# A change to a kernel

A Trainium2 kernel in Tile for eight cores. Each change is traced through the code before it is run; then its result is given, and at the end why.

## The inputs

From the reference program:

~~~python
kernel_name = 'mk_xattn_ffn_d1_seqx_r8_8a40aa'
~~~

The reference program's inputs, by name, type and shape, before any split over the cores:

~~~text
x: bfloat16 [4, 256, 128]
ctx_768: bfloat16 [4, 256, 96]
L0_xattn_q_w: bfloat16 [128, 128]
L0_xattn_q_b: bfloat16 [128]
L0_xattn_kv_w: bfloat16 [96, 256]
L0_xattn_kv_b: bfloat16 [256]
L0_xattn_proj_w: bfloat16 [128, 128]
L0_xattn_proj_b: bfloat16 [128]
L0_ffn_ln1_w: bfloat16 [128]
L0_ffn_ln2_w: bfloat16 [128]
L0_ffn_Wq: bfloat16 [128, 128]
L0_ffn_bq: bfloat16 [128]
L0_ffn_Wk: bfloat16 [128, 32]
L0_ffn_bk: bfloat16 [32]
L0_ffn_Wv: bfloat16 [128, 32]
L0_ffn_bv: bfloat16 [32]
L0_ffn_qn_w: bfloat16 [8]
L0_ffn_kn_w: bfloat16 [8]
L0_ffn_Wg: bfloat16 [8, 8]
L0_ffn_bg: bfloat16 [8]
L0_ffn_Wo: bfloat16 [128, 128]
L0_ffn_bo: bfloat16 [128]
L0_ffn_Wr: bfloat16 [128, 8]
L0_ffn_br: bfloat16 [8]
L0_ffn_W1: bfloat16 [8, 128, 512]
L0_ffn_b1: bfloat16 [8, 512]
L0_ffn_W2: bfloat16 [8, 256, 128]
L0_ffn_b2: bfloat16 [8, 128]
~~~

## The kernel

This version passes the check below.

~~~python
import numpy as np
import concourse.bass as bass
from concourse import mybir
F32 = mybir.dt.float32
BF = mybir.dt.bfloat16
HF = mybir.dt.float16
U32 = mybir.dt.uint32
I32 = mybir.dt.int32
AF = mybir.ActivationFunctionType
OP = mybir.AluOpType
AX = mybir.AxisListType
NEG = -1.0e30
QC, KC = 6.25, 8.0
SHIFT = 64.0
SC = 8.0 ** -0.5
def input_shard_spec():
    ab = ("core_a", "core_b")
    return {"x": (ab, "hbm", None), "ctx_768": (ab, None, None)}
def _core_table():
    inv = 1.0 / 10000.0 ** (np.arange(0, 8, 2, dtype=np.float32) / 8)
    t = np.arange(256, dtype=np.float32)
    f = t[:, None] * inv[None, :].astype(np.float32)
    c, s = np.cos(f), np.sin(f)
    tab = np.zeros((8, 128, 20), np.float32)
    for r in range(8):
        h = r % 2
        cc, ss = c[h * 128:(h + 1) * 128], s[h * 128:(h + 1) * 128]
        tab[r, :, 0:4] = cc
        tab[r, :, 4:8] = cc
        tab[r, :, 8:12] = -ss
        tab[r, :, 12:16] = ss
        tab[r, :, 16] = float(h)
    return tab.reshape(8 * 128, 20)
def _small_pack():
    p = np.arange(128)
    jm = ((p[:, None] // 8) % 4 == np.arange(4)[None, :]).astype(np.float32)
    iota = np.tile(np.arange(1, 9, dtype=np.float32), (128, 1))
    return np.concatenate([jm, iota], axis=1)
def _big_pack():
    p = np.arange(128)
    causal = np.where(p[:, None] <= p[None, :], 0.0, NEG).astype(np.float32)
    block = (p[:, None] // 8 == p[None, :] // 8).astype(np.float32)
    e8 = np.zeros((128, 128), np.float32)
    e8[:8] = (np.arange(8)[:, None] == p[None, :] % 8)
    return np.concatenate([causal, block, e8], axis=1)
def kernel(tc, ins, outs):
    nc = tc.nc
    with tc.sbuf_pool(name="sb", bufs=1) as sb, tc.psum_pool(name="ps", bufs=1) as ps:
        with tc.manual_schedule():
            small_d = nc.inline_tensor(_small_pack(), name="csmall")
            big_d = nc.inline_tensor(_big_pack(), name="cbig")
            core_d = nc.inline_tensor(_core_table(), name="ctab")
            tiles = _load(nc, sb, ins, (small_d, big_d, core_d))
            bad = _build(tc, nc, sb, ps, ins, outs, tiles, False)
            flag = nc.values_load(bad[0:1, 0:1], min_val=0, max_val=1 << 20, skip_runtime_bounds_check_because="a count of at most 8 * 128 * 32 head rows")
            with tc.If(flag > 0):
                _build(tc, nc, sb, ps, ins, outs, tiles, True)
def _load(nc, sb, ins, tables):
    W = lambda k: ins["L0_xattn_" + k]
    G = lambda k: ins["L0_ffn_" + k]
    row = lambda ap: ap[:].unsqueeze(0)
    col = lambda ap: ap[:].unsqueeze(1)
    dve, act, pool = nc.vector, nc.scalar, nc.gpsimd
    small_d, big_d, core_d = tables
    def T(shape, dt, name):
        return sb.tile(shape, dt, name=name)
    sp = nc.sync.dma_start
    x_sb = T([128, 128], BF, "x_sb")
    sp(out=x_sb[:], in_=ins["x"][:, :, :].rearrange("b n c -> (b n) c"))
    ctx_sb = T([128, 2, 96], BF, "ctx_sb")
    act.dma_start(out=ctx_sb[:], in_=ins["ctx_768"][:, :, :].rearrange("b (p k) c -> p (b k) c", k=2))
    act.preload_act_table_set("natural_log_exp_and_others")
    wkv = T([97, 256], BF, "wkv")
    sp(out=wkv[0:96, :], in_=W("kv_w")[:, :])
    cs = T([128, 12], F32, "cs")
    sp(out=cs[:], in_=small_d[:, :])
    wq = T([128, 128], BF, "wq")
    sp(out=wq[:], in_=W("q_w")[:, :])
    zz = T([128, 128], HF, "zz")
    dve.memset(zz[:], 0.0)
    rows = T([128, 384], BF, "rows")
    dve.memset(rows[:], 0.0)
    wp = T([128, 128], BF, "wp")
    sp(out=wp[:], in_=W("proj_w")[:, :])
    sp(out=rows[0:1, 0:128], in_=row(W("proj_b")))
    wqkv = T([128, 192], BF, "wqkv")
    sp(out=wqkv[:, 0:128], in_=G("Wq")[:, :])
    sp(out=wqkv[:, 128:160], in_=G("Wk")[:, :])
    sp(out=wqkv[:, 160:192], in_=G("Wv")[:, :])
    ln1c = T([128, 1], BF, "ln1c")
    sp(out=ln1c[:], in_=col(G("ln1_w")))
    qkn = T([128, 2, 8], BF, "qkn")
    sp(out=qkn[:, 0, :], in_=row(G("qn_w")).to_broadcast([128, 8]))
    sp(out=qkn[:, 1, :], in_=row(G("kn_w")).to_broadcast([128, 8]))
    core = T([128, 20], F32, "core")
    w1 = T([128, 8, 512], BF, "w1")
    w1v = G("W1")[:, :, :].rearrange("e d f -> d e f")
    w2 = T([128, 2, 8, 128], BF, "w2")
    sp(out=w1[:, 0:4, :], in_=w1v[:, 0:4, :])
    bB = T([128, 192], BF, "bB")
    sp(out=bB[:, 0:128], in_=row(G("bq")).to_broadcast([128, 128]))
    sp(out=bB[:, 128:160], in_=row(G("bk")).to_broadcast([128, 32]))
    sp(out=bB[:, 160:192], in_=row(G("bv")).to_broadcast([128, 32]))
    cb = T([128, 384], F32, "cb")
    sp(out=cb[:], in_=big_d[:, :])
    sp(out=w1[:, 4:8, :], in_=w1v[:, 4:8, :])
    wg = T([128, 9], BF, "wg")
    dve.memset(wg[:], 0.0)
    sp(out=wg[0:8, 0:8], in_=G("Wg")[:, :])
    sp(out=wg[0:8, 8:9], in_=col(G("bg")))
    wo = T([128, 128], BF, "wo")
    sp(out=wo[:], in_=G("Wo")[:, :])
    sp(out=rows[0:1, 128:256], in_=row(G("bo")))
    ln2c = T([128, 1], BF, "ln2c")
    sp(out=ln2c[:], in_=col(G("ln2_w")))
    wr = T([128, 8], BF, "wr")
    sp(out=wr[:], in_=G("Wr")[:, :])
    brB = T([128, 8], BF, "brB")
    sp(out=brB[:], in_=row(G("br")).to_broadcast([128, 8]))
    b1 = T([128, 512], BF, "b1")
    dve.memset(b1[:], 0.0)
    sp(out=b1[0:8, :], in_=G("b1")[:, :])
    b2 = T([128, 128], BF, "b2")
    dve.memset(b2[:], 0.0)
    sp(out=b2[0:8, :], in_=G("b2")[:, :])
    idb = T([128, 128], BF, "idb")
    idh = T([128, 128], HF, "idh")
    idf = T([128, 128], F32, "idf")
    oneh = T([128, 128], HF, "oneh")
    onef = T([128, 128], BF, "onef")
    pool.memset(onef[:], 1.0)
    pool.affine_select(idb[:], onef[:], pattern=[[-1, 128]], compare_op=OP.is_equal, fill=0.0, base=0, channel_multiplier=1)
    pool.dma_start(out=wkv[96:97, :], in_=row(W("kv_b")))
    pool.dma_start(out=rows[0:1, 256:384], in_=row(W("q_b")))
    ctxT = T([97, 256], BF, "ctxT")
    pool.memset(ctxT[96:97, :], 1.0)
    pool.tensor_copy(idh[:], idb[:])
    oh = T([128, 128], HF, "oh")
    pool.memset(oh[:, 8:128], 0.0)
    half = T([128, 1], F32, "half")
    pool.memset(half[:], -0.5)
    pool.tensor_copy(idf[:], idb[:])
    vA = T([128, 2, 16, 9], HF, "vA")
    pool.memset(vA[:], 1.0)
    vB = T([128, 2, 4, 9], HF, "vB")
    pool.memset(vB[:], 1.0)
    kz = T([128, 2, 4, 32], HF, "kz")
    pool.memset(kz[:], 0.0)
    qh = T([128, 152], HF, "qh")
    pool.memset(qh[:, 128:152], 0.0)
    pool.memset(oneh[:], 1.0)
    pid = pool.partition_id()
    pool.dma_start(out=core[:], in_=core_d[bass.ds(pid * 128, 128), :])
    return (x_sb, ctx_sb, wkv, cs, wq, rows, wp, wqkv, ln1c, qkn, core, w1, w2, bB, cb, wg, wo, ln2c, wr, brB,
            b1, b2, idb, idh, idf, oneh, onef, zz, ctxT, oh, half, vA, vB, kz, qh)
def _build(tc, nc, sb, ps, ins, outs, tiles, safe):
    out = outs[0]
    G = lambda k: ins["L0_ffn_" + k]
    mm, tr = nc.tensor.matmul, nc.tensor.transpose
    dve, act, pool = nc.vector, nc.scalar, nc.gpsimd
    def T(shape, dt, name):
        return sb.tile(shape, dt, name=name + ("_s" if safe else ""))
    def PS(shape, dt, name, tag):
        return ps.tile(shape, dt, name=name, tag=tag, bufs=1)
    def PSS(name):
        return ps.tile([128, 2, 512], F32, name=name, tag="S", bufs=2)
    (x_sb, ctx_sb, wkv, cs, wq, rows, wp, wqkv, ln1c, qkn, core, w1, w2, bB, cb, wg, wo, ln2c, wr, brB, b1, b2,
     idb, idh, idf, oneh, onef, zz, ctxT, oh, half, vA, vB, kz, qh) = tiles
    ones4 = onef[:].unsqueeze(1).to_broadcast([128, 4, 128])
    one4 = ones4[0:1]
    def warm(ap, n, own=False, width=2):
        for _ in range(0 if safe else n):
            mm(ap, zz[:], ones4[:, 0:width, :], start=own, stop=own)
    jm = cs[:, 0:4]
    iota1 = cs[:, 4:12]
    def rsq(src, n, name, scale, eps):
        a = T([128, n], F32, name + "_a")
        act.activation(a[:], src, AF.Ln, scale=scale, bias=eps)
        r = T([128, n], F32, name + "_r")
        act.activation(r[:], a[:], AF.Exp, scale=-0.5)
        return r
    st0 = T([128, 6], F32, "st0")
    dve.bn_stats(st0[:], x_sb[:])
    mv0 = T([128, 2], F32, "mv0")
    dve.bn_aggr(mv0[:], st0[:])
    p_w = PSS("p_w0")
    warm(p_w[:, 0, :], 4, True, 4)
    warm(p_w[:, 0, 0:256], 1, True)
    p_ct = PS([96, 256], BF, "p_ct", "m0")
    for k in range(2):
        tr(p_ct[:, k * 128:(k + 1) * 128], ctx_sb[:, k, :], idb[:])
    dve.tensor_copy(ctxT[0:96, :], p_ct[:])
    r0 = rsq(mv0[:, 1:2], 1, "r0", 1.0, 1e-5)
    xl = T([128, 128], HF, "xl")
    dve.tensor_scalar(xl[:], x_sb[:], mv0[:, 0:1], r0[:], OP.subtract, OP.mult)
    xc = T([128, 128], F32, "xc")
    pool.tensor_scalar(xc[:], x_sb[:], mv0[:, 0:1], None, OP.subtract)
    warm(p_w[:, 0, 0:256], 2, True)
    p_kA = [PS([128, 128], F32, f"p_kA{k}", f"o{k}") for k in range(2)]
    for k in range(2):
        mm(p_kA[k][:], wkv[:, 0:128], ctxT[:, k * 128:(k + 1) * 128], start=True, stop=True)
    p_q = PS([128, 128], F32, "p_q", "m0")
    mm(p_q[:], rows[:, 256:384], onef[:], start=True, stop=False)
    p_xT = PS([128, 128], HF, "p_xT", "m1")
    warm(p_w[:, 0, 0:256], 1, True)
    tr(p_xT[:], xl[:], idh[:])
    warm(p_w[:, 0, 0:256], 2, True)
    kM = T([128, 2, 4, 128], HF, "kM")
    kc = T([128, 2, 128], HF, "kc")
    def clamp(dst, src, c):
        if safe:
            dve.tensor_copy(dst, src)
        else:
            dve.tensor_scalar(dst, src, -c, c, OP.max, OP.min)
    def kmask(k, j, eng):
        if eng is act:
            act.activation(kM[:, k, j, :], kc[:, k, :], AF.Copy, scale=jm[:, j:j + 1])
        else:
            dve.tensor_scalar(kM[:, k, j, :], kc[:, k, :], jm[:, j:j + 1], None, OP.mult)
    for k in range(2):
        clamp(kc[:, k, :], p_kA[k][:], KC)
    xlT = T([128, 128], HF, "xlT")
    dve.tensor_copy(xlT[:], p_xT[:])
    kmask(0, 1, act)
    kmask(0, 3, act)
    kmask(0, 0, dve)
    mm(p_q[:], wq[:], xlT[:], start=False, stop=True)
    kmask(0, 2, dve)
    qT = T([128, 128], HF, "qT")
    clamp(qT[:], p_q[:], QC)
    for j in range(4):
        kmask(1, j, dve)
    p_v = PS([128, 2, 128], F32, "p_v", "m1")
    for k in range(2):
        mm(p_v[:, k, :], ctxT[:, k * 128:(k + 1) * 128], wkv[:, 128:256], start=True, stop=True)
    dve.tensor_copy(vA[:, :, :, 0:8], p_v[:].rearrange("p k (h d) -> p k h d", d=8))
    pidv = dve.partition_id()
    slot = bass.ds((pidv // 2) * 2, 1)
    P1 = T([128, 2, 16, 128], BF, "P1")
    p_ow = [PS([128, 512], F32, f"p_o{a}", f"o{a}") for a in range(2)]
    p_o = [t[:, 0:72].rearrange("p (h d) -> p h d", d=9) for t in p_ow]
    rl = T([128, 16], F32, "rl")
    o1 = T([128, 16, 8], HF, "o1")
    def true_max(name, heads):
        nmx = T([128, 16], F32, name + "_n")
        for h in range(16):
            p_tok = PS([128, 2, 128], F32, f"{name}_t{h}", "o1")
            heads(h, p_tok)
            m2_ = T([128, 2], F32, f"{name}_m{h}")
            dve.tensor_reduce(m2_[:], p_tok[:], AX.X, OP.max)
            if name == "max2":
                dve.tensor_tensor(m2_[:, 1:2], m2_[:, 1:2], sb2[:], OP.add)
            dve.tensor_tensor(nmx[:, h:h + 1], m2_[:, 0:1], m2_[:, 1:2], OP.max)
        dve.tensor_scalar(nmx[:], nmx[:], -1.0, None, OP.mult)
        p_mT = PS([16, 128], F32, name + "_p", "o1")
        mm(p_mT[:], nmx[:], idf[:], start=True, stop=True)
        mT = T([128, 128], F32, name + "_T")
        dve.memset(mT[:], 0.0)
        dve.tensor_copy(mT[0:16, :], p_mT[:])
        spread = T([128, 16, 128], F32, name + "_s")
        pool.affine_select(spread[:], mT[:].unsqueeze(1).to_broadcast([128, 16, 128]), pattern=[[-1, 16], [0, 128]], compare_op=OP.is_equal, fill=0.0, base=0, channel_multiplier=1)
        return spread
    if safe:
        sb2 = T([128, 1], F32, "sb2")
        pool.tensor_scalar(sb2[:], core[:, 16:17], 1.0, 1.0e30, OP.subtract, OP.mult)
        onesf = T([128, 128], F32, "onesf")
        pool.memset(onesf[:], 1.0)
        def heads1(h, p_tok):
            sl = slice(32 * (h // 4), 32 * (h // 4) + 32)
            for k in range(2):
                mm(p_tok[:, k, :], qT[sl, :], kM[sl, k, h % 4, :], start=True, stop=True)
        max1 = true_max("max1", heads1)
    def s1(k, gp):
        p_s = PSS(f"s{gp}{k}")
        for j in range(4):
            for gg in range(2):
                g = 2 * gp + gg
                sl = slice(32 * g, 32 * g + 32)
                mm(p_s[:, gg, j * 128:(j + 1) * 128], kM[sl, k, j, :], qT[sl, :], start=True, stop=not safe)
                if safe:
                    mm(p_s[:, gg, j * 128:(j + 1) * 128], onesf[:], max1[:, 4 * g + j, :], start=False, stop=True)
        act.activation(P1[:, k, 8 * gp:8 * gp + 8, :].rearrange("p h n -> p (h n)"), p_s[:].rearrange("p a f -> p (a f)"), AF.Exp, scale=SC, bias=0.0 if safe else -SHIFT)
    def pv(po, P, V, k, gp):
        for h in range(8):
            mm(po[gp][:, h, :], P[:, k, 8 * gp + h, :], V(k, 8 * gp + h), start=False, stop=(k == 1 and h == 7))
    def norm_heads(po, r, o, gp):
        a = 8 * gp
        dve.reciprocal(r[:, a:a + 8], po[gp][:, :, 8])
        dve.tensor_tensor(o[:, a:a + 8, :], po[gp][:, :, 0:8], r[:, a:a + 8].unsqueeze(2).to_broadcast([128, 8, 8]), OP.mult)
    def opened(w):
        mm(w[:, 0:256], zz[:], ones4[:, 0:2, :], start=True, stop=False)
    v1 = lambda k, h: vA[:, k, h, :]
    s1(0, 0)
    s1(0, 1)
    opened(p_ow[1])
    w1a = p_ow[1][:, 0:256]
    warm(w1a, 2)
    p_x1 = PS([128, 128], F32, "p_x1", "m0")
    mm(p_x1[:], idf[:], xc[:], start=True, stop=False)
    s1(1, 0)
    p_x1T = PS([128, 128], F32, "p_x1T", "m1")
    mm(p_x1T[:], xc[:], idf[:], start=True, stop=False)
    wps = T([128, 1], F32, "wps")
    wpm = T([128, 1], F32, "wpm")
    wpc = T([128, 128], HF, "wpc")
    pbs = T([128, 1], F32, "pbs")
    pbm = T([128, 1], F32, "pbm")
    pbc = T([128, 128], HF, "pbc")
    for w_, s_, m_, c_ in ((rows[:, 0:128], pbs, pbm, pbc), (wp[:], wps, wpm, wpc)):
        dve.tensor_reduce(s_[:], w_, AX.X, OP.add)
        dve.tensor_scalar(m_[:], s_[:], 1.0 / 128, None, OP.mult)
        dve.tensor_scalar(c_[:], w_, m_[:], None, OP.subtract)
    lim = T([128, 4], F32, "lim")
    okk = T([128, 3], F32, "okk")
    fit2 = T([128, 1], F32, "fit2")
    if safe:
        dve.memset(fit2[:], 1.0)
    else:
        for a, t in enumerate((qT[:], kc[:].rearrange("p k n -> p (k n)"), qkn[:, 0, :], qkn[:, 1, :])):
            dve.tensor_reduce(lim[:, a:a + 1], t, AX.X, OP.max, apply_absolute_value=True)
        dve.tensor_tensor(okk[:, 2:3], lim[:, 2:3], lim[:, 3:4], OP.mult)
        dve.tensor_scalar(fit2[:], okk[:, 2:3], 80.0 / (8.0 * SC), None, OP.is_lt)
    opened(p_ow[0])
    pv(p_o, P1, v1, 0, 0)
    s1(1, 1)
    warm(w1a, 1)
    pv(p_o, P1, v1, 0, 1)
    warm(w1a, 1)
    mm(p_x1[:], oneh[:], pbc[:], start=False, stop=False)
    mm(p_x1T[:], pbc[:], oneh[:], start=False, stop=False)
    pv(p_o, P1, v1, 1, 0)
    norm_heads(p_o, rl, o1, 0)
    warm(w1a, 2)
    pv(p_o, P1, v1, 1, 1)
    p_w = PSS("p_w1")
    w1b = p_w[:, 0, 0:256]
    warm(w1b, 3, True)
    ln1f = T([128, 1], F32, "ln1f")
    pool.tensor_copy(ln1f[:], ln1c[:])
    wl = T([128, 192], HF, "wl")
    pool.tensor_scalar(wl[:], wqkv[:], ln1f[:], None, OP.mult)
    qkf = T([128, 2, 8], F32, "qkf")
    pool.tensor_scalar(qkf[:, 0, :], qkn[:, 0, :], SC, fit2[:], OP.mult, OP.mult)
    pool.tensor_copy(qkf[:, 1, :], qkn[:, 1, :])
    rope = T([128, 2, 20, 8], HF, "rope")
    for t in range(2):
        tb = core[:, 8 * t:8 * t + 8].unsqueeze(1)
        pool.tensor_tensor(rope[:, t, 0:16, :], tb.to_broadcast([128, 16, 8]), qkf[:, 0:1, :].to_broadcast([128, 16, 8]), OP.mult)
        pool.tensor_tensor(rope[:, t, 16:20, :], tb.to_broadcast([128, 4, 8]), qkf[:, 1:2, :].to_broadcast([128, 4, 8]), OP.mult)
    caus = T([128, 128], BF, "caus")
    pool.tensor_copy(caus[:], cb[:, 0:128])
    vF = T([128, 4, 9], HF, "vF")
    pool.tensor_copy(vF[:, :, 8], core[:, 16:17].to_broadcast([128, 4]))
    blk = cb[:, 128:256]
    e8 = T([128, 128], BF, "e8")
    pool.tensor_copy(e8[:], cb[:, 256:384])
    wof = T([128, 128], BF, "wof")
    pool.tensor_scalar(wof[:], wo[:], 0.5, None, OP.mult)
    ln2f = T([128, 1], F32, "ln2f")
    pool.tensor_copy(ln2f[:], ln2c[:])
    wrf = T([128, 8], F32, "wrf")
    pool.tensor_scalar(wrf[:], wr[:], ln2f[:], None, OP.mult)
    norm_heads(p_o, rl, o1, 1)
    p_oT = PS([128, 128], HF, "p_oT", "o0")
    tr(p_oT[:], o1[:].rearrange("p h d -> p (h d)"), idh[:])
    warm(w1b, 2, True)
    oT = T([128, 128], HF, "oT")
    dve.tensor_copy(oT[:], p_oT[:])
    mm(p_x1[:], oT[:], wpc[:], start=False, stop=True)
    mm(p_x1T[:], wpc[:], oT[:], start=False, stop=True)
    warm(w1b, 3, True)
    junk = T([128, 128], F32, "junk")
    var = T([128, 1], F32, "var")
    act.activation(junk[:], p_x1[:], AF.Square, scale=128.0 ** -0.5, accum_out=var[:])
    x1T = T([128, 128], HF, "x1T")
    dve.tensor_copy(x1T[:], p_x1T[:])
    r2 = rsq(var[:], 1, "r2", 1.0 + 1e-6, 1e-11)
    r1 = rsq(var[:], 1, "r1", 1.0, 1e-5)
    p_qkv = PS([128, 192], F32, "p_qkv", "o1")
    mm(p_qkv[:], x1T[:], wl[:], start=True, stop=True)
    p_t0 = [PSS(f"t{gp}0") for gp in range(2)]
    for gp in range(2):
        for gg in range(2):
            mm(p_t0[gp][:, gg, :].rearrange("p (j n) -> p j n", j=4), idb[:], caus[:].unsqueeze(1).to_broadcast([128, 4, 128]), start=True, stop=False)
    warm(p_t0[1][:, 1, 0:256], 9)
    qs = T([128, 160], HF, "qs")
    dve.scalar_tensor_tensor(qs[:], p_qkv[:, 0:160], r2[:], bB[:, 0:160], OP.mult, OP.add)
    sq = T([128, 160], F32, "sq")
    dve.tensor_tensor(sq[:], qs[:], qs[:], OP.mult)
    ssq = T([128, 20], F32, "ssq")
    dve.tensor_reduce(ssq[:], sq[:].rearrange("p (h d) -> p h d", d=8), AX.X, OP.add)
    rn = rsq(ssq[:], 20, "rn", 0.125, 1e-6)
    zc = T([128, 129], F32, "zc")
    z = zc[:, 0:128]
    pool.memset(zc[:, 128:129], (128.0 * 1e-6) ** 0.5)
    act.activation(z, p_x1[:], AF.Copy, scale=r1[:])
    m1 = T([128, 20, 8], HF, "m1")
    m2 = T([128, 20, 8], HF, "m2")
    m3 = T([128, 20, 8], HF, "m3")
    qsv = qs[:].rearrange("p (h d) -> p h d", d=8)
    dve.tensor_tensor(m1[:], qsv, rope[:, 0], OP.mult)
    dve.tensor_tensor(m2[:, :, 0:4], qsv[:, :, 4:8], rope[:, 1, :, 0:4], OP.mult)
    dve.tensor_tensor(m2[:, :, 4:8], qsv[:, :, 0:4], rope[:, 1, :, 4:8], OP.mult)
    send = T([128, 64], HF, "send")
    dve.scalar_tensor_tensor(send[:, 32:64], p_qkv[:, 160:192], r2[:], bB[:, 160:192], OP.mult, OP.add)
    dve.tensor_tensor(m3[:], m1[:], m2[:], OP.add)
    rnk = rn[:, 16:20].unsqueeze(2).to_broadcast([128, 4, 8])
    dve.tensor_tensor(kz[:, 0, :, 0:8], m3[:, 16:20], rnk, OP.mult)
    dve.tensor_tensor(qh[:, 0:128].rearrange("p (h d) -> p h d", d=8), m3[:, 0:16], rn[:, 0:16].unsqueeze(2).to_broadcast([128, 16, 8]), OP.mult)
    dve.tensor_tensor(send[:, 0:32].rearrange("p (g d) -> p g d", d=8), m3[:, 16:20], rnk, OP.mult)
    every = T([128, 8, 64], HF, "every")
    with tc.collective(replica_groups=[list(range(8))], shared_outs=[every[:]], sems=1) as cc:
        (recv,) = cc.sems
        inc = cc.remote_dma_broadcast_einops(every[:], send[:], remote_sem=recv, repeat="R p f -> S p R f")
        cc.wait_inc(recv, inc, acquire=[every[:]])
    for k in range(0 if safe else 2):
        pool.memset(w2[0:1, k, 0, 0:1], 0.0)
        nc.sync.dma_start(out=w2[:, k, :, :], in_=G("W2")[:, k * 128:(k + 1) * 128, :].rearrange("e f d -> f e d"))
    pool.tensor_copy(vB[:, 0, :, 0:8], send[:, 32:64].rearrange("p (g d) -> p g d", d=8))
    cidx = T([128, 8, 128], HF, "cidx")
    pool.tensor_tensor(cidx[:], idh[:].unsqueeze(1).to_broadcast([128, 8, 128]), iota1.unsqueeze(2).to_broadcast([128, 8, 128]), OP.mult)
    q4T = T([128, 4, 128], HF, "q4T")
    p_kT = PS([128, 128], HF, "p_kT", "o0")
    tr(p_kT[:], kz[:, 0].rearrange("p g d -> p (g d)"), idh[:])
    p_q4 = [PS([128, 2, 128], HF, f"p_q4{a}", ("m1", "o1")[a]) for a in range(2)]
    for a in range(2):
        for b in range(2):
            j = 2 * a + b
            tr(p_q4[a][:, b, :], qh[:, 8 * j:8 * j + 128], idh[:])
    p_x2w = PS([128, 512], F32, "p_x2", "m0")
    p_x2 = p_x2w[:, 0:128]
    w2a = p_x2w[:, 0:256]
    opened(p_x2w)
    warm(w2a, 2)
    kT2 = T([128, 2, 128], HF, "kT2")
    dve.tensor_copy(kT2[:, 0, :], p_kT[:])
    dve.tensor_copy(q4T[:, 0:2, :], p_q4[0][:])
    act.copy(q4T[:, 2:4, :], p_q4[1][:])
    P2 = T([128, 2, 16, 128], BF, "P2")
    def e2(k, gp, p_s):
        act.activation(P2[:, k, 8 * gp:8 * gp + 8, :].rearrange("p h n -> p (h n)"), p_s[:].rearrange("p a f -> p (a f)"), AF.Exp, bias=sb2[:] if safe and k else 0.0)
    def own_block():
        for gp in range(2):
            for a in range(2):
                for gg in range(2):
                    g = 2 * gp + gg
                    sl = slice(32 * g, 32 * g + 8)
                    mm(p_t0[gp][:, gg, a * 256:(a + 1) * 256], kT2[sl, 0, :], q4T[sl, 2 * a:2 * a + 2, :], start=False, stop=(a == 1 and not safe))
            if safe:
                for gg in range(2):
                    mm(p_t0[gp][:, gg, :].rearrange("p (j n) -> p j n", j=4), onesf[:], max2[:, 8 * gp + 4 * gg:8 * gp + 4 * gg + 4, :], start=False, stop=True)
            e2(0, gp, p_t0[gp])
    if not safe:
        own_block()
    dve.tensor_copy(kz[:, 1, :, 0:8], every[:, slot, 0:32].rearrange("p o (g d) -> p (o g) d", d=8))
    dve.tensor_scalar(vF[:, :, 0:8], every[:, slot, 32:64].rearrange("p o (g d) -> p (o g) d", d=8), core[:, 16:17], None, OP.mult)
    warm(w2a, 1)
    p_wg = PS([128, 9], F32, "p_wg", "m1")
    mm(p_wg[:], e8[:], wg[:], start=True, stop=True)
    wgb = T([128, 16, 8], HF, "wgb")
    bgh = T([128, 1], F32, "bgh")
    p_kR = PS([128, 128], HF, "p_kR", "o0")
    tr(p_kR[:], kz[:, 1].rearrange("p g d -> p (g d)"), idh[:])
    mm(p_x2w[:, 0:129], idf[:], zc[:], start=False, stop=False)
    warm(w2a, 2)
    dve.tensor_copy(kT2[:, 1, :], p_kR[:])
    if safe:
        def heads2(h, p_tok):
            sl = slice(32 * (h // 4), 32 * (h // 4) + 8)
            mm(p_tok[:, 0, :], caus[:], idb[:], start=True, stop=False)
            mm(p_tok[:, 0, :], q4T[sl, h % 4, :], kT2[sl, 0, :], start=False, stop=True)
            mm(p_tok[:, 1, :], q4T[sl, h % 4, :], kT2[sl, 1, :], start=True, stop=True)
        max2 = true_max("max2", heads2)
        own_block()
    dve.tensor_tensor(wgb[:], blk.rearrange("p (h d) -> p h d", d=8), p_wg[:, 0:8].unsqueeze(1).to_broadcast([128, 16, 8]), OP.mult)
    dve.tensor_scalar(bgh[:], p_wg[:, 8:9], 0.5, None, OP.mult)
    def s2(gp):
        p_s = PSS(f"t{gp}1")
        for gg in range(2):
            g = 2 * gp + gg
            sl = slice(32 * g, 32 * g + 8)
            mm(p_s[:, gg, :], kT2[sl, 1, :], q4T[sl, :, :], start=True, stop=not safe)
            if safe:
                mm(p_s[:, gg, :], onesf[:], max2[:, 4 * g:4 * g + 4, :], start=False, stop=True)
        e2(1, gp, p_s)
    p_o2w = [PS([128, 72], F32, f"p_o2{a}", f"o{a}") for a in range(2)]
    p_o2 = [t[:].rearrange("p (h d) -> p h d", d=9) for t in p_o2w]
    rl2 = T([128, 16], F32, "rl2")
    o2 = T([128, 16, 8], HF, "o2")
    v2 = lambda k, h: (vB[:, 0, h // 4, :] if k == 0 else vF[:, h // 4, :])
    s2(0)
    for a in range(2):
        mm(p_o2w[a][:], zz[:], ones4[:, 0, 0:72], start=True, stop=False)
    warm(w2a, 2)
    pv(p_o2, P2, v2, 0, 0)
    s2(1)
    p_x2T = PS([128, 128], F32, "p_x2T", "m1")
    mm(p_x2T[:], z, idf[:], start=True, stop=False)
    warm(w2a, 2)
    pv(p_o2, P2, v2, 0, 1)
    pv(p_o2, P2, v2, 1, 0)
    norm_heads(p_o2, rl2, o2, 0)
    mm(p_x2, onef[:], rows[:, 128:256], start=False, stop=False)
    mm(p_x2T[:], rows[:, 128:256], onef[:], start=False, stop=False)
    warm(w2a, 1)
    pv(p_o2, P2, v2, 1, 1)
    warm(w2a, 4)
    tw = T([128, 1], F32, "tw")
    act.activation(tw[:], P2[:, 1, 15, 127:128], AF.Tanh)
    norm_heads(p_o2, rl2, o2, 1)
    p_oT2 = PS([128, 128], HF, "p_oT2", "o0")
    tr(p_oT2[:], o2[:].rearrange("p h d -> p (h d)"), idh[:])
    warm(w2a, 2)
    oT2 = T([128, 128], HF, "oT2")
    dve.tensor_copy(oT2[:], p_oT2[:])
    p_g = PSS("p_g")[:, 0, 0:128]
    mm(p_g, wgb[:].rearrange("p h d -> p (h d)"), oT2[:], start=True, stop=True)
    p_yw = PS([128, 512], F32, "p_y", "o1")
    p_y = p_yw[:, 0:128]
    opened(p_yw)
    w2b = p_yw[:, 0:256]
    mm(p_y, idb[:], x_sb[:], start=False, stop=False)
    mm(p_y, oT[:], wp[:], start=False, stop=False)
    warm(w2b, 2)
    th = T([128, 128], F32, "th")
    act.activation(th[:], p_g, AF.Tanh, scale=0.5, bias=bgh[:])
    og = T([128, 128], HF, "og")
    dve.scalar_tensor_tensor(og[:], th[:], 1.0, oT2[:], OP.add, OP.mult)
    mm(p_x2, og[:], wof[:], start=False, stop=True)
    mm(p_x2T[:], wof[:], og[:], start=False, stop=True)
    warm(w2b, 3)
    ms = T([128, 1], F32, "ms")
    junk2 = T([128, 129], F32, "junk2")
    act.activation(junk2[:], p_x2w[:, 0:129], AF.Square, scale=128.0 ** -0.5, accum_out=ms[:])
    x2T = T([128, 128], F32, "x2T")
    dve.tensor_copy(x2T[:], p_x2T[:])
    r3 = T([128, 1], F32, "r3")
    pool.tensor_tensor(r3[:], ms[:], half[:], OP.pow)
    if not safe:
        rr = T([128, 2, 16], F32, "rr")
        ok = T([128, 2, 16], F32, "ok")
        for a, (r, lo, hi) in enumerate(((rl, 1.0e-36, 1.0e31), (rl2, 1.0e-30, 1.0e20))):
            pool.tensor_scalar(rr[:, a, :], r[:], lo, hi, OP.max, OP.min)
    p_lg = PS([128, 8], F32, "p_lg", "o0")
    mm(p_lg[:], x2T[:], wrf[:], start=True, stop=True)
    mm(p_y, idf[:], z, start=False, stop=False)
    mm(p_y, og[:], wof[:], start=False, stop=False)
    mm(p_y, onef[:], rows[:, 0:128], start=False, stop=False)
    mm(p_y, onef[:], rows[:, 128:256], start=False, stop=False)
    warm(w2b, 5)
    lg = T([128, 8], F32, "lg")
    dve.scalar_tensor_tensor(lg[:], p_lg[:], r3[:], brB[:], OP.mult, OP.add)
    h2 = T([128, 128], HF, "h2")
    act.activation(h2[:], p_x2, AF.Copy, scale=r3[:])
    mx = T([128, 8], F32, "mx")
    dve.max(mx[:], lg[:])
    ix = T([128, 8], U32, "ix")
    dve.max_index(ix[:], mx[:], lg[:])
    ix1 = T([128, 1], F32, "ix1")
    dve.tensor_scalar(ix1[:], ix[:, 0:1], 1.0, None, OP.add)
    D = T([128, 8, 128], HF, "D")
    for a in range(2):
        dve.tensor_scalar(D[:, 4 * a:4 * a + 4, :], cidx[:, 4 * a:4 * a + 4, :], ix1[:], None, OP.is_equal)
    dve.tensor_scalar(oh[:, 0:8], iota1, ix1[:], None, OP.is_equal)
    hm = T([128, 8, 128], HF, "hm")
    p_hS = PSS("p_hS")
    p_h = [PS([128, 256], F32, "p_h0", "m0")[:], PS([128, 256], F32, "p_h1", "m1")[:], p_hS[:, 0, 0:256], PS([128, 256], F32, "p_h3", "o0")[:]]
    p_ot = p_hS[:, 1, 0:128]
    p_m = PSS("p_m")
    for i in range(4):
        mm(p_h[i], h2[:], D[:, 2 * i:2 * i + 2, :], start=True, stop=True)
    mm(p_ot, oh[:], idh[:], start=True, stop=True)
    for a in range(2):
        mm(p_m[:, a, :], oneh[:], D[:, 4 * a:4 * a + 4, :], start=True, stop=True)
    for i in range(4):
        dst = hm[:, 2 * i:2 * i + 2, :].rearrange("p e n -> p (e n)")
        if i % 2 == 0:
            act.activation(dst, p_h[i], AF.Copy, scale=ln2f[:])
        else:
            dve.tensor_scalar(dst, p_h[i], ln2f[:], None, OP.mult)
    ohT = T([128, 128], BF, "ohT")
    act.copy(ohT[:], p_ot)
    am = T([128, 2, 8, 128], HF, "am")
    mB = T([128, 8, 128], HF, "mB")
    t2 = T([128, 2, 128], F32, "t2")
    ac = T([128, 2, 128], HF, "ac")
    def up(k, c, p_u, experts):
        f0 = 256 * c + 128 * k
        for e in experts:
            mm(p_u, w1[:, e, f0:f0 + 128], hm[:, e, :], start=(e == 0), stop=False)
        if experts[-1] == 7:
            mm(p_u, b1[:, f0:f0 + 128], ohT[:], start=False, stop=True)
    def gate(k, p_u):
        act.activation(t2[:, k, :], p_u, AF.Tanh, scale=0.5)
    def glu(k, p_u):
        dve.scalar_tensor_tensor(ac[:, k, :], t2[:, k, :], 1.0, p_u, OP.add, OP.mult)
    def widen(a):
        act.activation(mB[:, 4 * a:4 * a + 4, :].rearrange("p e n -> p (e n)"), p_m[:, a, :], AF.Copy, scale=0.5)
    def mask(k):
        for a in range(2):
            dve.tensor_tensor(am[:, k, 4 * a:4 * a + 4, :], mB[:, 4 * a:4 * a + 4, :], ac[:, k:k + 1, :].to_broadcast([128, 4, 128]), OP.mult)
    p_u01 = PS([128, 128], F32, "p_u01", "m0")
    p_u00 = PS([128, 128], F32, "p_u00", "m1")
    up(0, 1, p_u01[:], range(8))
    widen(0)
    gate(0, p_u01[:])
    widen(1)
    up(0, 0, p_u00[:], range(8))
    if not safe:
        okc = T([128, 1], HF, "okc")
        for a, r in enumerate((rl, rl2)):
            dve.tensor_tensor(ok[:, a, :], rr[:, a, :], r[:], OP.is_equal)
        dve.tensor_reduce(okk[:, 2:3], ok[:].rearrange("p a h -> p (a h)"), AX.X, OP.min)
        dve.tensor_scalar(okk[:, 0:1], lim[:, 0:1], QC, fit2[:], OP.is_lt, OP.mult)
        dve.tensor_scalar(okk[:, 1:2], lim[:, 1:2], KC, okk[:, 2:3], OP.is_lt, OP.mult)
        dve.tensor_tensor(okc[:], okk[:, 0:1], okk[:, 1:2], OP.mult)
        p_ok = PSS("p_ok")[0:1, 0, 0:1]
        mm(p_ok, okc[:], oneh[:, 0:1], start=True, stop=True)
        oks = T([1, 1], F32, "oks")
    glu(0, p_u00[:])
    if not safe:
        dve.tensor_copy(oks[:], p_ok)
        oka = T([1, 8, 1], F32, "oka")
        with tc.collective(replica_groups=[list(range(8))], shared_outs=[oka[:]], sems=1) as cc:
            (recv,) = cc.sems
            inc = cc.remote_dma_broadcast_einops(oka[:], oks[:], remote_sem=recv, repeat="R p f -> S p R f")
            cc.wait_inc(recv, inc, acquire=[oka[:]])
        bad = T([1, 1], I32, "bad")
        oksum = T([1, 1], F32, "oksum")
    mask(0)
    p_u11 = PS([128, 128], F32, "p_u11", "o0")
    p_u10 = PS([128, 128], F32, "p_u10", "m0")
    up(1, 1, p_u11[:], range(8))
    gate(1, p_u11[:])
    up(1, 0, p_u10[:], range(8))
    mm(p_y, ohT[:], b2[:], start=False, stop=False)
    glu(1, p_u10[:])
    mask(1)
    if not safe:
        dve.tensor_reduce(oksum[:], oka[:].rearrange("p r f -> p (r f)"), AX.X, OP.add)
        dve.tensor_scalar(bad[:], oksum[:], -1.0, 1024.0, OP.mult, OP.add)
    for k in range(2):
        for e in range(8):
            mm(p_y, am[:, k, e, :], w2[:, k, e, :], start=False, stop=(k == 1 and e == 7))
    res = T([128, 128], BF, "res")
    dve.tensor_copy(res[:], p_y)
    fin = T([128, 1024], BF, "fin")
    with tc.collective(replica_groups=[list(range(8))], shared_outs=[fin[:]], sems=1) as cc:
        (recv,) = cc.sems
        inc = cc.remote_dma_broadcast_einops(fin[:], res[:], remote_sem=recv, repeat="R (a b) f -> S (R a) (b f)", sizes={"b": 8})
        cc.wait_inc(recv, inc, acquire=[fin[:]])
    nc.sync.dma_start(out=out[:, :, :].rearrange("b (q j) c -> (b q) (j c)", j=8), in_=fin[:])
    return None if safe else bad
~~~

## The check

Each version is built for the chip and then run in the instruction-level simulator with its race detector on. The run must end, and the outputs must be finite and agree with the reference within bounds. A version can fail by a data race, a semaphore race, a deadlock, NaN or inf, wrong values, a read of memory that it has not written, or a refusal by the build. The simulator fills memory that was never written with NaN and refuses most reads of bytes that still belong to an earlier tile. Tile gives a tile its slot at its first write; tiles of one tag take their slots in the order in which the code first writes them, while other ready work may be reordered; a deadlock over slots is found when the kernel is built.

## Change 1, to the kernel above

~~~diff
--- before.py
+++ after.py
@@ -35,7 +35,7 @@
     p = np.arange(128)
     jm = ((p[:, None] // 8) % 4 == np.arange(4)[None, :]).astype(np.float32)
     iota = np.tile(np.arange(1, 9, dtype=np.float32), (128, 1))
-    return np.concatenate([jm, iota], axis=1)
+    return np.concatenate([jm, iota, -KC * jm, KC * jm], axis=1)
 def _big_pack():
     p = np.arange(128)
     causal = np.where(p[:, None] <= p[None, :], 0.0, NEG).astype(np.float32)
@@ -72,7 +72,7 @@
     act.preload_act_table_set("natural_log_exp_and_others")
     wkv = T([97, 256], BF, "wkv")
     sp(out=wkv[0:96, :], in_=W("kv_w")[:, :])
-    cs = T([128, 12], F32, "cs")
+    cs = T([128, 20], F32, "cs")
     sp(out=cs[:], in_=small_d[:, :])
     wq = T([128, 128], BF, "wq")
     sp(out=wq[:], in_=W("q_w")[:, :])
@@ -186,53 +186,52 @@
     p_w = PSS("p_w0")
     warm(p_w[:, 0, :], 4, True, 4)
     warm(p_w[:, 0, 0:256], 1, True)
-    p_ct = PS([96, 256], BF, "p_ct", "m0")
+    p_ct = [PS([96, 128], BF, "p_ct0", "m0")[:], PSS("p_ct1")[0:96, 0, 0:64].bitcast(BF)]
     for k in range(2):
-        tr(p_ct[:, k * 128:(k + 1) * 128], ctx_sb[:, k, :], idb[:])
-    dve.tensor_copy(ctxT[0:96, :], p_ct[:])
+        tr(p_ct[k], ctx_sb[:, k, :], idb[:])
+    warm(p_w[:, 0, 0:256], 2, True)
     r0 = rsq(mv0[:, 1:2], 1, "r0", 1.0, 1e-5)
     xl = T([128, 128], HF, "xl")
     dve.tensor_scalar(xl[:], x_sb[:], mv0[:, 0:1], r0[:], OP.subtract, OP.mult)
+    act.copy(ctxT[0:96, 0:128], p_ct[0])
+    dve.tensor_copy(ctxT[0:96, 128:256], p_ct[1])
     xc = T([128, 128], F32, "xc")
     pool.tensor_scalar(xc[:], x_sb[:], mv0[:, 0:1], None, OP.subtract)
-    warm(p_w[:, 0, 0:256], 2, True)
+    p_xT = PS([128, 128], HF, "p_xT", "m1")
+    tr(p_xT[:], xl[:], idh[:])
     p_kA = [PS([128, 128], F32, f"p_kA{k}", f"o{k}") for k in range(2)]
     for k in range(2):
         mm(p_kA[k][:], wkv[:, 0:128], ctxT[:, k * 128:(k + 1) * 128], start=True, stop=True)
     p_q = PS([128, 128], F32, "p_q", "m0")
     mm(p_q[:], rows[:, 256:384], onef[:], start=True, stop=False)
-    p_xT = PS([128, 128], HF, "p_xT", "m1")
-    warm(p_w[:, 0, 0:256], 1, True)
-    tr(p_xT[:], xl[:], idh[:])
-    warm(p_w[:, 0, 0:256], 2, True)
     kM = T([128, 2, 4, 128], HF, "kM")
-    kc = T([128, 2, 128], HF, "kc")
-    def clamp(dst, src, c):
+    def kmask(k, j):
         if safe:
-            dve.tensor_copy(dst, src)
+            dve.tensor_scalar(kM[:, k, j, :], p_kA[k][:], jm[:, j:j + 1], None, OP.mult)
         else:
-            dve.tensor_scalar(dst, src, -c, c, OP.max, OP.min)
-    def kmask(k, j, eng):
-        if eng is act:
-            act.activation(kM[:, k, j, :], kc[:, k, :], AF.Copy, scale=jm[:, j:j + 1])
-        else:
-            dve.tensor_scalar(kM[:, k, j, :], kc[:, k, :], jm[:, j:j + 1], None, OP.mult)
-    for k in range(2):
-        clamp(kc[:, k, :], p_kA[k][:], KC)
+            dve.tensor_scalar(kM[:, k, j, :], p_kA[k][:], cs[:, 12 + j:13 + j], cs[:, 16 + j:17 + j], OP.max, OP.min)
     xlT = T([128, 128], HF, "xlT")
     dve.tensor_copy(xlT[:], p_xT[:])
-    kmask(0, 1, act)
-    kmask(0, 3, act)
-    kmask(0, 0, dve)
+    kmask(0, 0)
+    kmask(0, 1)
     mm(p_q[:], wq[:], xlT[:], start=False, stop=True)
-    kmask(0, 2, dve)
     qT = T([128, 128], HF, "qT")
-    clamp(qT[:], p_q[:], QC)
+    if safe:
+        dve.tensor_copy(qT[:], p_q[:])
+    else:
+        dve.tensor_scalar(qT[:], p_q[:], -QC, QC, OP.max, OP.min)
+    kmask(0, 2)
+    kmask(0, 3)
     for j in range(4):
-        kmask(1, j, dve)
+        kmask(1, j)
+    lim = T([128, 5], F32, "lim")
+    if not safe:
+        for k in range(2):
+            dve.tensor_reduce(lim[:, 3 + k:4 + k], p_kA[k][:], AX.X, OP.max, apply_absolute_value=True)
     p_v = PS([128, 2, 128], F32, "p_v", "m1")
     for k in range(2):
         mm(p_v[:, k, :], ctxT[:, k * 128:(k + 1) * 128], wkv[:, 128:256], start=True, stop=True)
+    warm(p_w[:, 0, 0:256], 1, True)
     dve.tensor_copy(vA[:, :, :, 0:8], p_v[:].rearrange("p k (h d) -> p k h d", d=8))
     pidv = dve.partition_id()
     slot = bass.ds((pidv // 2) * 2, 1)
@@ -272,24 +271,27 @@
         max1 = true_max("max1", heads1)
     def s1(k, gp):
         p_s = PSS(f"s{gp}{k}")
-        for j in range(4):
-            for gg in range(2):
-                g = 2 * gp + gg
+        for b in range(2):
+            j = 2 * gp + b
+            for g in range(4):
                 sl = slice(32 * g, 32 * g + 32)
-                mm(p_s[:, gg, j * 128:(j + 1) * 128], kM[sl, k, j, :], qT[sl, :], start=True, stop=not safe)
+                to = p_s[:, g // 2, (g % 2 * 2 + b) * 128:(g % 2 * 2 + b) * 128 + 128]
+                mm(to, kM[sl, k, j, :], qT[sl, :], start=True, stop=not safe)
                 if safe:
-                    mm(p_s[:, gg, j * 128:(j + 1) * 128], onesf[:], max1[:, 4 * g + j, :], start=False, stop=True)
+                    mm(to, onesf[:], max1[:, 4 * g + j, :], start=False, stop=True)
         act.activation(P1[:, k, 8 * gp:8 * gp + 8, :].rearrange("p h n -> p (h n)"), p_s[:].rearrange("p a f -> p (a f)"), AF.Exp, scale=SC, bias=0.0 if safe else -SHIFT)
     def pv(po, P, V, k, gp):
         for h in range(8):
             mm(po[gp][:, h, :], P[:, k, 8 * gp + h, :], V(k, 8 * gp + h), start=False, stop=(k == 1 and h == 7))
-    def norm_heads(po, r, o, gp):
+    def norm_heads(po, r, o, gp, split=lambda ap: ap):
         a = 8 * gp
         dve.reciprocal(r[:, a:a + 8], po[gp][:, :, 8])
-        dve.tensor_tensor(o[:, a:a + 8, :], po[gp][:, :, 0:8], r[:, a:a + 8].unsqueeze(2).to_broadcast([128, 8, 8]), OP.mult)
+        dve.tensor_tensor(o, split(po[gp][:, :, 0:8]), split(r[:, a:a + 8].unsqueeze(2).to_broadcast([128, 8, 8])), OP.mult)
     def opened(w):
         mm(w[:, 0:256], zz[:], ones4[:, 0:2, :], start=True, stop=False)
-    v1 = lambda k, h: vA[:, k, h, :]
+    v1 = lambda k, i: vA[:, k, 4 * (i % 8 // 2) + 2 * (i // 8) + i % 2, :]
+    by2 = lambda ap: ap.rearrange("p (g b) d -> p g b d", b=2)
+    o1v = o1[:].rearrange("p (g b) d -> p g b d", b=4)
     s1(0, 0)
     s1(0, 1)
     opened(p_ow[1])
@@ -310,15 +312,14 @@
         dve.tensor_reduce(s_[:], w_, AX.X, OP.add)
         dve.tensor_scalar(m_[:], s_[:], 1.0 / 128, None, OP.mult)
         dve.tensor_scalar(c_[:], w_, m_[:], None, OP.subtract)
-    lim = T([128, 4], F32, "lim")
     okk = T([128, 3], F32, "okk")
     fit2 = T([128, 1], F32, "fit2")
     if safe:
         dve.memset(fit2[:], 1.0)
     else:
-        for a, t in enumerate((qT[:], kc[:].rearrange("p k n -> p (k n)"), qkn[:, 0, :], qkn[:, 1, :])):
+        for a, t in enumerate((qT[:], qkn[:, 0, :], qkn[:, 1, :])):
             dve.tensor_reduce(lim[:, a:a + 1], t, AX.X, OP.max, apply_absolute_value=True)
-        dve.tensor_tensor(okk[:, 2:3], lim[:, 2:3], lim[:, 3:4], OP.mult)
+        dve.tensor_tensor(okk[:, 2:3], lim[:, 1:2], lim[:, 2:3], OP.mult)
         dve.tensor_scalar(fit2[:], okk[:, 2:3], 80.0 / (8.0 * SC), None, OP.is_lt)
     opened(p_ow[0])
     pv(p_o, P1, v1, 0, 0)
@@ -329,7 +330,7 @@
     mm(p_x1[:], oneh[:], pbc[:], start=False, stop=False)
     mm(p_x1T[:], pbc[:], oneh[:], start=False, stop=False)
     pv(p_o, P1, v1, 1, 0)
-    norm_heads(p_o, rl, o1, 0)
+    norm_heads(p_o, rl, o1v[:, :, 0:2, :], 0, by2)
     warm(w1a, 2)
     pv(p_o, P1, v1, 1, 1)
     p_w = PSS("p_w1")
@@ -360,7 +361,7 @@
     pool.tensor_copy(ln2f[:], ln2c[:])
     wrf = T([128, 8], F32, "wrf")
     pool.tensor_scalar(wrf[:], wr[:], ln2f[:], None, OP.mult)
-    norm_heads(p_o, rl, o1, 1)
+    norm_heads(p_o, rl, o1v[:, :, 2:4, :], 1, by2)
     p_oT = PS([128, 128], HF, "p_oT", "o0")
     tr(p_oT[:], o1[:].rearrange("p h d -> p (h d)"), idh[:])
     warm(w1b, 2, True)
@@ -499,7 +500,7 @@
     warm(w2a, 2)
     pv(p_o2, P2, v2, 0, 1)
     pv(p_o2, P2, v2, 1, 0)
-    norm_heads(p_o2, rl2, o2, 0)
+    norm_heads(p_o2, rl2, o2[:, 0:8, :], 0)
     mm(p_x2, onef[:], rows[:, 128:256], start=False, stop=False)
     mm(p_x2T[:], rows[:, 128:256], onef[:], start=False, stop=False)
     warm(w2a, 1)
@@ -507,7 +508,7 @@
     warm(w2a, 4)
     tw = T([128, 1], F32, "tw")
     act.activation(tw[:], P2[:, 1, 15, 127:128], AF.Tanh)
-    norm_heads(p_o2, rl2, o2, 1)
+    norm_heads(p_o2, rl2, o2[:, 8:16, :], 1)
     p_oT2 = PS([128, 128], HF, "p_oT2", "o0")
     tr(p_oT2[:], o2[:].rearrange("p h d -> p (h d)"), idh[:])
     warm(w2a, 2)
@@ -612,7 +613,8 @@
             dve.tensor_tensor(ok[:, a, :], rr[:, a, :], r[:], OP.is_equal)
         dve.tensor_reduce(okk[:, 2:3], ok[:].rearrange("p a h -> p (a h)"), AX.X, OP.min)
         dve.tensor_scalar(okk[:, 0:1], lim[:, 0:1], QC, fit2[:], OP.is_lt, OP.mult)
-        dve.tensor_scalar(okk[:, 1:2], lim[:, 1:2], KC, okk[:, 2:3], OP.is_lt, OP.mult)
+        dve.tensor_tensor(lim[:, 3:4], lim[:, 3:4], lim[:, 4:5], OP.max)
+        dve.tensor_scalar(okk[:, 1:2], lim[:, 3:4], KC, okk[:, 2:3], OP.is_lt, OP.mult)
         dve.tensor_tensor(okc[:], okk[:, 0:1], okk[:, 1:2], OP.mult)
         p_ok = PSS("p_ok")[0:1, 0, 0:1]
         mm(p_ok, okc[:], oneh[:, 0:1], start=True, stop=True)
~~~

### Trace

**Step 1. The hunks in order.**
- `_small_pack` and `cs` go from 12 to 20 columns: `-KC * jm` at 12:16, `KC * jm` at 16:20.
- `p_ct` becomes two tiles: `p_ct0` on tag m0, and a 64-word piece of an "S" tile bitcast to BF. The copies split between `act.copy` and DVE.
- `p_xT` (m1) moves ahead of `p_kA` (o0, o1).
- `kc` and `clamp` go. `kmask` reads `p_kA[k]` in PSUM with two pointer scalars.
- `lim` grows to 5 columns and is filled partly from `p_kA`.
- One `warm` on `p_w` moves after `p_v`.
- `s1` takes `j = 2 * gp + b` and g in 0..3, destination bank `g // 2`.
- `norm_heads` takes its output as an argument, with `split`. `v1` gets a new index; `by2` and `o1v` are new.
- `okk` terms use new `lim` columns.

**Step 2. Table.** The concatenated width is 4 + 8 + 4 + 4 = 20, and `cs` is [128, 20] F32. `jm = cs[:, 0:4]` and `iota1 = cs[:, 4:12]` are unchanged. For j = 3 the scalars are columns 15 and 19, both written by `sp(out=cs[:], in_=small_d[:, :])`.

**Step 3. Context transpose.** `[0:96, 0, 0:64].bitcast(BF)` gives 128 two-byte elements, the width of one transposed [96, 128] result. The input `ctx_sb[:, k, :]` is [128, 96] BF, so the output dtype matches. The run starts on a word boundary and has even length, so each 2-byte element lands at its own address. The ACT and DVE copies write disjoint halves of `ctxT`, and row 96 comes from the pool memset. Both readings of PSUM are legal for bf16.

**Step 4. Can the "S" slots deadlock?** `p_w0` takes one slot and `p_ct1` the other. `p_ct1` has its last reader in `dve.tensor_copy(ctxT[0:96, 128:256], p_ct[1])`, which waits on PE and on `xl`. `xl` waits on `r0` from ACT, and ACT's copy comes later. `p_w0` ends at the warm after `p_v`, before `s1(0, 0)` on PE. In the safe build `warm` emits nothing, so `p_w0` takes no slot. No cycle appears.

**Step 5. m0, m1, o0, o1.** On m0, `p_q` follows `p_ct0`, freed by `act.copy`. On m1, `p_v` follows `p_xT`, freed by the `xlT` copy. On o0 and o1, `p_ow` follows `p_kA`, whose last readers are now the `lim` reductions; these depend only on the K matmuls. The total stays at 4 + 4 = 8 banks.

**Step 6. Does the merged mask and clamp give the same K?** With jm = 1 it is min(max(x, -8), 8). With jm = 0, x = 3 gives max 3, min 0; x = -3 gives 0, then 0. The safe branch multiplies by `jm`. One tensor input from PSUM with two F32 pointer scalars is within the rules. The values match the old path.

**Step 7. Limits.** `lim` 0 holds |q|, 1 and 2 the norm weights, 3 and 4 the raw |k|. `okk[:, 2:3]` multiplies columns 1 and 2. Columns 3 and 4 are combined before the `KC` test. Raw |k| < 8 is the same question as clamped |k| < 8, apart from fp16 rounding. The safe build never reads `lim`.

**Step 8. Head permutation in `s1`.** For gp = 0, g = 0, b = 0: bank 0, columns 0:128, P1 index 0, head 0. For gp = 0, g = 2, b = 1: j = 1, bank 1, slot 1, index 5, head 9; `v1` with i = 5 gives 4*2 + 0 + 1 = 9. For gp = 1, g = 3, b = 1: j = 3, index 15, head 15; `v1` gives 12 + 2 + 1 = 15. In the safe build `max1[:, 4 * g + j, :]` names the same head.

**Step 9. Normalisation.** `po[gp]` position 2g + b goes to `o1v[:, g, 0:2]` or `[:, g, 2:4]`, that is head 4g + 2gp + b. Each operand has at most three free dimensions, [4, 2, 8]; input steps are 18, 9, 1. The Trainium skill names a tensor_tensor layout of three 3-D patterns, with partitions counted apart. `rl` is permuted, but only its range is tested. This agrees with the second attention's call forms too.

**Step 10. Which row tile writes which bank?** The old loop had `g = 2 * gp + gg` and destination `p_s[:, gg, ...]`. At gp = 0 row tile 0 (partitions 0:32) wrote only the first bank, and row tile 1 only the second. The new destination is `p_s[:, g // 2, ...]` inside `for g in range(4)`.

First trip, s1(0, 0), b = 0:
- g = 0: operands at partitions 0:32, bank 0, columns 0:128.
- g = 1: operands at 32:64, bank 0, columns 256:384.
- g = 2: operands at 64:96, bank 1, columns 0:128.
- g = 3: operands at 96:128, bank 1, columns 256:384.

b = 1 repeats this one slot on. The last call, s1(1, 1), has the same bank map.

Is that ordered? Each matmul has K = 32 and starts in its own row group, with all 128 output partitions. g = 0 and g = 1 are adjacent in the queue, touch different row strips, and write one bank over all four quadrants. The Trainium skill's PSUM page says different row tiles may not access one PSUM bank at the same time, that software must keep them apart, and that such pairs raise PSUM_COLLISION at four or more fp32 columns. Each write here has 128 columns. Disjoint columns do not help, since the conflict goes by bank and quadrant.

**Step 11. Does anything separate the two?** The Trainium skill's TensorE page says matmuls of different row groups run together, about 4 ns apart at their starts; in-order completion does not remove the overlap. Both are matmuls that write the same tile, and two TensorE instructions get queue order only and no semaphore. In the optimistic build no instruction lies between them. In the safe build a full-height `onesf` matmul lies between, which perhaps shields it; the optimistic build is exposed in any case.

**Step 12. Similar places elsewhere.** `own_block` and `s2` still use `g = 2 * gp + gg` with bank gg, one row tile per bank. Their mixed neighbours are full-height matmuls. `heads1` keeps one `sl` for each `p_tok`. Only the changed `s1` mixes small row tiles in a bank.

**Step 13. Weighing.** Values, slots and operands close. The remaining fault is met at `s1(0, 0)`, on every run: row tiles 0 and 1 write bank 0 and row tiles 2 and 3 write bank 1 with nothing between. The forecast is a PSUM bank conflict between those matmuls. The main doubt is whether the race detector models row tiles.

Verdict before the run: it fails with a data race (chance of passing: 20 in 100).

### Result

The version failed with a data race.

~~~text
concourse.bass_interp.WorkerRaceCondition: Worker process crashed during simulation: 1 (exit code 1), 2 (exit code 1), 3 (exit code 1), 4 (exit code 1), 5 (exit code 1), 6 (exit code 1), 7 (exit code 1), 8 (exit code 1)
Worker 1 raised bass_rust.PsumBankConflict: PSUM bank conflict (core 0): PE WRITE(s00_251) and the earlier PE WRITE(s00_251) both use PSUM bank 2, partitions 0-31, and nothing orders them: the earlier instruction is PE instruction #36 and engine PE is only synchronized with PE instructions through #28. PSUM collision: two Tensor Engine matmuls from different row tiles (stationary operands at SBUF partitions 0 and 32, tiling mode 32x128) write the same PSUM bank quadrant (partitions 0-127 and 0-127) without ordering. The PE array runs different row tiles of one tiling mode concurrently; on trn2 [cut]
Prior Instruction I-252 :  PE Matmult wait:S[DVE_88]>=13 out=[dt.float32@s00_251_set:[[1024, 128], [1, 128]]] in=[dt.float16@qT_228_set:[[128, 32], [1, 128]], dt.float16@kM_222_set:[[1024, 32], [1, 128]]] start_tensor_calc=True stop_tensor_calc=True tile_size=(32, 128) tile_position=(0, 0) ldweights=False  layer=timed_kernel
Current Instruction I-253 :  PE Matmult out=[dt.float32@s00_251_set+256:[[1024, 128], [1, 128]]] in=[dt.float16@qT_228_set+4096:[[128, 32], [1, 128]], dt.float16@kM_222_set+32768:[[1024, 32], [1, 128]]] start_tensor_calc=True stop_tensor_calc=True tile_size=(32, 128) tile_position=(32, 0) ldweights=False  layer=timed_kernel
Prior Instruction Traceback:
File "kernel.py", line 54, in kernel
bad = _build(tc, nc, sb, ps, ins, outs, tiles, False)
File "kernel.py", line 295, in _build
s1(0, 0)
File "kernel.py", line 279, in s1
mm(to, kM[sl, k, j, :], qT[sl, :], start=True, stop=not safe)
Current Instruction Traceba
~~~

## Trying a fix

Step 10 found this: I-252 is g = 0 (SBUF partition 0), I-253 is g = 1 (partition 32), both in bank 2 through `g // 2`; PE is synchronized through #28, before #36. The repair is to give each bank one row tile while keeping the `j` pairs.

~~~diff
--- before.py
+++ after.py
@@ -221,8 +221,9 @@
     else:
         dve.tensor_scalar(qT[:], p_q[:], -QC, QC, OP.max, OP.min)
-    kmask(0, 2)
-    kmask(0, 3)
-    for j in range(4):
-        kmask(1, j)
+    kmask(1, 0)
+    kmask(1, 1)
+    for k in range(2):
+        kmask(k, 2)
+        kmask(k, 3)
     lim = T([128, 5], F32, "lim")
     if not safe:
@@ -270,15 +271,19 @@
                 mm(p_tok[:, k, :], qT[sl, :], kM[sl, k, h % 4, :], start=True, stop=True)
         max1 = true_max("max1", heads1)
-    def s1(k, gp):
-        p_s = PSS(f"s{gp}{k}")
-        for b in range(2):
-            j = 2 * gp + b
-            for g in range(4):
-                sl = slice(32 * g, 32 * g + 32)
-                to = p_s[:, g // 2, (g % 2 * 2 + b) * 128:(g % 2 * 2 + b) * 128 + 128]
-                mm(to, kM[sl, k, j, :], qT[sl, :], start=True, stop=not safe)
-                if safe:
-                    mm(to, onesf[:], max1[:, 4 * g + j, :], start=False, stop=True)
-        act.activation(P1[:, k, 8 * gp:8 * gp + 8, :].rearrange("p h n -> p (h n)"), p_s[:].rearrange("p a f -> p (a f)"), AF.Exp, scale=SC, bias=0.0 if safe else -SHIFT)
+    def s1(gp, a):
+        p_s = PSS(f"s{gp}{a}")
+        for k in range(2):
+            for b in range(2):
+                j = 2 * gp + b
+                c = 256 * k + 128 * b
+                for gg in range(2):
+                    g = 2 * a + gg
+                    sl = slice(32 * g, 32 * g + 32)
+                    to = p_s[:, gg, c:c + 128]
+                    mm(to, kM[sl, k, j, :], qT[sl, :], start=True, stop=not safe)
+                    if safe:
+                        mm(to, onesf[:], max1[:, 4 * g + j, :], start=False, stop=True)
+        i = 8 * gp + 4 * a
+        act.activation(P1[:, :, i:i + 4, :].rearrange("p k (g b) n -> p g k (b n)", b=2), p_s[:].rearrange("p g (k f) -> p g k f", k=2), AF.Exp, scale=SC, bias=0.0 if safe else -SHIFT)
     def pv(po, P, V, k, gp):
         for h in range(8):
~~~

Each call now puts one row tile in each bank, and a bank's next tile waits for the exponential. A bank holds two chunks times two heads, 512 columns; P1 index 8*gp + 2*g + b is kept, so `v1` and the normalisation stand. The printed call order writes both halves of a pair before its `pv`. The new risk is the three-dimensional activation pattern and its rearrange, or a later fault; both seem smaller than the gain. Chance of passing: 85 in 100.

The patched version passed the check.

The pass bears out the cause: with one row tile per bank in each `s1` call, the conflict is gone. The patch cures it and keeps the head order. It gives up change 1's start after two masks: the first exponential now waits for `kmask` of both chunks, four masks in place of two, as many as in the kernel before the change. The reordered `kmask` lines are not proven alone, and the patched version was not run on a chip.

## Why change 1 failed

The deciding rule is the one that step 10 takes from the PSUM page: matmuls of different row tiles of one tiling mode may not write one bank and quadrant unless something orders them. Before the change, `g = 2 * gp + gg` with bank `gg` kept one row tile in each bank of a tile.

A chip would meet the fault too: the same page gives a measured error 1004 at four or more fp32 columns per matmul, and each write here has 128.

The trace in hindsight. The forecast was right. Steps 10 and 11 decided it, and the result settles step 13's doubt: the detector does model row tiles.

Step 5 is false in one place: "On o0 and o1, `p_ow` follows `p_kA`". In the safe build `true_max("max1", heads1)` puts its `p_tok` tiles and `p_mT` on o1 between them. The `lim` reductions that the step names as last readers exist only under `if not safe`. No deadlock follows from either.

Step 11's suggestion that the full-height `onesf` matmul shields the safe build stays a guess, since the message speaks of row tiles of one tiling mode. The patched version does not lean on it: its `s1` gives each bank one row tile in both builds.

To carry over. When a change reorders matmuls that use only some of the array's row groups, or moves their outputs, list for each one the operand's start partition and the PSUM bank it writes; two different row tiles of one tiling mode with nothing ordering them must not meet in one bank and quadrant, even at disjoint columns.
